# A change to a kernel

A Trainium2 kernel in raw Bass. Each change is traced through the code before it is run; then its result is given, and at the end why.

## The inputs

From the reference program:

~~~python
kernel_name = 'mk_vit_tower_d1_tok_img1024_r4_e19257'
~~~

The reference program's inputs, by name, type and shape:

~~~text
x: float32 [32, 3, 64, 64]
L0_tok_W: float32 [256, 768]
L0_tok_b: float32 [256]
L0_tok_pos_emb: float32 [16, 256]
L0_attn_W_kqv: float32 [256, 768]
L0_attn_b_kqv: float32 [768]
L0_attn_W_proj: float32 [256, 256]
L0_attn_b_proj: float32 [256]
L0_attn_slopes: float32 [16]
L0_ffn_fast_b: float32 [16, 16]
L0_ffn_w_fc: float32 [1024, 256]
L0_ffn_w_proj: float32 [256, 1024]
L0_ffn_u: float32 [1024, 16]
L0_ffn_v: float32 [16, 256]
L0_ffn_gate: float32 []
~~~

## The kernel

This version passes the check below. Parts that the changes do not touch are left out, as marked.

~~~python
from contextlib import ExitStack
import numpy as np
import concourse.bass as bass
from concourse import mybir
F32 = mybir.dt.float32
F32R = mybir.dt.float32r
BF16 = mybir.dt.bfloat16
ALU = mybir.AluOpType
ACT = mybir.ActivationFunctionType
AX = mybir.AxisListType
P = 128
IMAGES, CH, IMG, PATCH = 32, 3, 64, 16
SIDE = IMG // PATCH
S = SIDE * SIDE
TOK = IMAGES * S
FEAT = CH * PATCH * PATCH
E = 256
H, D = 16, 16
HID, RANK = 1024, 16
KF, KE, KH = FEAT // P, E // P, HID // P
HALVES = 2
HT = TOK // HALVES
# ... lines 23 to 25 left out
HPG = P // D
GRP = H // HPG
# ... lines 28 to 35 left out
FOLD = 4 * 2 * RANK
# ... lines 37 to 45 left out
C_KB = C_QB + GRP
C_VB = C_KB + GRP
C_END = C_VB + GRP
def build_program(nc, head, pos, tail, consts, w_q, w_k, w_v, w_fc, w_mlp, w_proj, proj_bias, u_t0, v_t0,
                  fb, out_t):
    with ExitStack() as ctx:
        def sb(name, shape, dt=F32):
            return ctx.enter_context(nc.sbuf_tensor(name, shape, dt))
        def sem(name):
            return ctx.enter_context(nc.semaphore(name))
        psum = ctx.enter_context(nc.psum_tensor("psum", [P, 8, 512], F32))
        bank = [psum[:, i, :] for i in range(8)]
# ... lines 58 to 61 left out
        kqv_sb = sb("kqv_sb", [P, 3, KE, E])
        proj_sb = sb("proj_sb", [P, KE, E])
        proj_bias_sb = sb("proj_bias_sb", [P, E])
        fc_sb = sb("fc_sb", [P, KH, E])
        mlp_sb = sb("mlp_sb", [P, KE, HID])
        u_sb = sb("u_sb", [RANK, HID])
        v_sb = sb("v_sb", [P, KE, RANK])
        fb_sb = sb("fb_sb", [RANK, RANK])
# ... lines 70 to 78 left out
        k_bias = const_sb[:, C_KB:C_KB + GRP]
# ... lines 80 to 82 left out
        table_junk = sb("table_junk", [P, 1])
        eps_sb = sb("eps_sb", [P, 1])
# ... lines 85 to 92 left out
        fc_sum = sb("fc_sum", [P, KH])
        mlp_sum = sb("mlp_sum", [P, KE])
        fc_scale = sb("fc_scale", [P, 4, KH])
        mlp_scale = sb("mlp_scale", [P, 3, KE])
        abs_junk = sb("abs_junk", [P, E], BF16)
        fc_tern = sb("fc_tern", [P, KH, E], BF16)
        mlp_tern = sb("mlp_tern", [P, KE, HID], BF16)
        fc_t = sb("fc_t", [P, KE, HID], F32R)
# ... lines 101 to 103 left out
        u_t = sb("u_t", [FOLD, HID], F32R)
        h1 = sb("h1", [P, BLOCKS, E])
        h2 = h1
# ... lines 107 to 115 left out
        k_sb = sb("k_sb", [P, HALVES, GRP, HT])
        k_spread = sb("k_spread", [P, HALVES, SCORES, QUAD, S])
        v_sb2 = sb("v_sb2", [P, HALVES, BH, E])
# ... lines 119 to 125 left out
        y_duo = sb("y_duo", [P, 2, GRP * BH, PPB, PAIR])
        yt = sb("yt", [P, HALVES, GRP, HT])
        h2_t = sb("h2_t", [P, HALVES, KE, HT])
        low_t = sb("low_t", [FOLD, HALVES, HT], F32R)
        RING = 3
        relu = head_sb[:, :, :].rearrange("p k t -> p (k t)")[:, 0:RING * 512].rearrange(
            "p (r a t) -> p r a t", r=RING, a=2)
        sq = kqv_sb[:, :, :, :].rearrange("p w k n -> p (w k n)").rearrange("p (r a t) -> p r a t", r=RING, a=2)
        sq_hi = sb("sq_hi", [P, RING, 2, HT], F32R)
        sq_lo = sb("sq_lo", [P, RING, 2, HT], F32R)
        out_sb = tail_sb[:, :, :, :].rearrange("p b k t -> p (b k t)")[:, 0:HALVES * KE * HT].rearrange(
            "p (f m t) -> p f m t", f=HALVES, m=KE)
        tok_ps = [bank[b][:, 0:E] for b in range(BLOCKS)]
        zt_ps = [bank[4], bank[5]]
        q_ps = [bank[6], bank[3]]
# ... lines 141 to 158 stand in the diff
        const_in = sem("const_in")
# ... lines 160 to 166 stand in the diff
        warm_set = sem("warm_set")
        eps_set = sem("eps_set")
        q_zero = sem("q_zero")
        posb_done = sem("posb_done")
        identr_done = sem("identr_done")
        identbf_done = sem("identbf_done")
        alibi_step = sem("alibi_step")
        q_w_hi, k_w_hi, v_w_hi = sem("q_w_hi"), sem("k_w_hi"), sem("v_w_hi")
# ... lines 175 to 180 stand in the diff
        fc_cmp = sem("fc_cmp")
# ... lines 182 to 187 stand in the diff
        mlpt_turned = sem("mlpt_turned")
        mlpt_ready = sem("mlpt_ready")
        uf_done = sem("uf_done")
        u_step = sem("u_step")
        ut_turned = sem("ut_turned")
        ut_ready = sem("ut_ready")
# ... lines 194 to 196 left out
        var1 = sem("var1")
        std1 = sem("std1")
# ... lines 199 to 203 left out
        zt_lo_ready = sem("zt_lo_ready")
        q_done = sem("q_done")
        k_done = sem("k_done")
        v_done = sem("v_done")
        q_copied = sem("q_copied")
        k_copied = sem("k_copied")
        k_spread_act = sem("k_spread_act")
        k_spread_dve = sem("k_spread_dve")
# ... lines 212 to 215 left out
        shift_ready = sem("shift_ready")
# ... lines 217 to 225 left out
        h2_ready = sem("h2_ready")
# ... lines 227 to 234 left out
        h2t_turned = sem("h2t_turned")
        h2t_ready = sem("h2t_ready")
        low_done = sem("low_done")
        low_hi_ready = sem("low_hi_ready")
        low_ready = sem("low_ready")
        fc_done = sem("fc_done")
        relu_ready = sem("relu_ready")
        sq_ready = sem("sq_ready")
        sq_hi_ready = sem("sq_hi_ready")
        sq_lo_ready = sem("sq_lo_ready")
# ... lines 245 to 247 left out
        block = ctx.enter_context(nc.Block())
        WARM_PRODUCTS = 14
        STEPS = KH // 2
# ... lines 251 to 256 stand in the diff
                if k == LAST:
                    sp.dma_start(pos_sb[:, :, :], pos).then_inc(pos_in, 16)
                sp.dma_start(head_sb[:, k, :], head[:, k, :]).then_inc(head_in[k], 16)
# ... lines 260 to 277 stand in the diff
                    sp.wait_ge(out_ready, f * KE + m + 1)
                    sp.dma_start(out_t[m * P:(m + 1) * P, f * HT:(f + 1) * HT],
                                 out_sb[:, f, m, :]).then_inc(out_done, 16)
            sp.wait_ge(out_done, 16 * HALVES * KE)
        @block.tensor
        def _(pe):
            def embed(k, b):
                lhs = head_sb[:, k, b * P:(b + 1) * P] if b < BH else tail_sb[:, b - BH, k, :]
                return pe.matmul(tok_ps[b], lhs, head_sb[:, k, HT:HT + E], start=k == 0, stop=k == KF - 1)
            def turn(f, src, dst, ready, signal):
                for b in range(BH):
                    pe.wait_ge(ready, f * BH + b + 1)
                    for k in range(KE):
                        mm = pe.transpose(dst[:, k * HT + b * P:k * HT + (b + 1) * P],
                                          src[:, f * BH + b, k * P:(k + 1) * P], ident)
                mm.then_inc(signal, 1)
            def qkv(f, which, ps, w_hi, w_lo, signal):
# ... lines 295 to 297 left out
                pe.wait_ge(zt_lo_ready, f + 1)
                for g in range(GRP):
                    c = slice(g * P, (g + 1) * P)
# ... lines 301 to 305 left out
                mm.then_inc(signal, 1)
            def query(f):
                qkv(f, Q, q_ps, q_w_hi, q_w_lo, q_done)
            def key(f):
                qkv(f, K, k_ps, k_w_hi, k_w_lo, k_done)
            def value(f):
                pe.wait_ge(v_w_hi, 1)
                pe.wait_ge(v_w_lo, 1)
                pe.wait_ge(zt_hi_ready, f + 1)
                pe.wait_ge(zt_lo_ready, f + 1)
                for b in range(BH):
                    t = slice(b * P, (b + 1) * P)
                    for k in range(KE):
                        hi, lo = kqv_hi[:, V, k, :], kqv_lo[:, V, k, :]
                        for i, (part, w) in enumerate(((zt_hi, hi), (zt_hi, lo), (zt_lo, hi))):
                            mm = pe.matmul(v_ps[f][:, b * E:(b + 1) * E], part[f][:, k, t], w,
                                           start=k == 0 and i == 0, stop=k == KE - 1 and i == 2)
                mm.then_inc(v_done, 1)
            def score_bias(f):
                pe.wait_ge(alibi_step, 4)
                pe.wait_ge(identr_done, 1)
                for r in range(2):
                    for i, part in enumerate((alibi_hi, alibi_lo)):
                        bias = part[:, r * HPG:(r + 1) * HPG, :].rearrange("p (o h) s -> p o (h s)", o=1)
                        pe.matmul(s_ps[f][:, r, :], ident_r[:, :], bias.broadcast_to([P, BH, HPG * S]),
                                  start=i == 0, stop=False, skip_group_check=True)
# ... lines 332 to 339 stand in the diff
                        c = (b * GRP + g) * QUAD * S
                        for j in range(PPB):
                            n = b * PPB + j
                            for i in range(2):
                                for r in range(2):
                                    rows = slice(r * 64, (r + 1) * 64)
# ... lines 346 to 351 left out
            def values(f):
                pe.wait_ge(v_copied, f + 1)
                for b in range(BH):
                    pe.wait_ge(pt_ready, f * BH + b + 1)
                    for g in range(GRP):
                        for i in range(QUAD):
# ... lines 358 to 360 left out
                            for j in range(PPB):
                                keys = slice(j * PAIR, (j + 1) * PAIR)
# ... lines 363 to 367 left out
            def project(f):
                pe.wait_ge(proj_in, 16)
                pe.wait_ge(yt_ready, f + 1)
                for b in range(BH):
                    for g in range(GRP):
                        mm = pe.matmul(o_ps[f * BH + b], yt[:, f, g, b * P:(b + 1) * P], proj_sb[:, g, :],
# ... lines 374 to 380 stand in the diff
                mm.then_inc(uf_done, 1)
            def turn_u():
                pe.wait_ge(u_step, 6)
                for i in range(2):
                    for m in range(4):
                        mm = pe.transpose(ut_ps[i][:, m * P:(m + 1) * P],
                                          u_fold[:, 4 * i + m, :, :, :, :].bitcast(F32), ident)
                    mm.then_inc(ut_turned, 1)
            def turn_fc(i):
                pe.wait_ge(identbf_done, 1)
                pe.wait_ge(fc_ternary, KH // 2 * (i + 1))
                for k in range(KE):
                    for m in range(4):
                        c = (k * 4 + m) * P
                        mm = pe.transpose(fct_ps[i][:, c:c + P], fc_tern[:, 4 * i + m, k * P:(k + 1) * P],
                                          ident_bf[:, :])
                mm.then_inc(fct_turned, 1)
            def turn_mlp():
                pe.wait_ge(mlp_ternary, KE)
                for i in range(2):
                    for m in range(4):
                        for o in range(KE):
                            c = (m * KE + o) * P
                            mm = pe.transpose(mlpt_ps[i][:, c:c + P],
# ... lines 405 to 415 left out
            def hidden_main(f, j):
                n = f * STEPS + j
                pe.wait_ge(fct_ready, j // 2 + 1)
# ... lines 419 to 425 left out
            def hidden_low(f, j):
                pe.wait_ge(ut_ready, 2)
                pe.wait_ge(low_ready, f + 1)
# ... lines 429 to 437 left out
            def mlp_out(f, j):
                n = f * STEPS + j
                pe.wait_ge(sq_hi_ready, n + 1)
                pe.wait_ge(sq_lo_ready, n + 1)
                last = j == STEPS - 1
# ... lines 443 to 454 left out
            for _ in range(WARM_PRODUCTS):
                pe.matmul(bank[7][:, 0:HT], warm[:, 0:P], warm[:, :], start=True, stop=True)
# ... lines 457 to 471 left out
                embed(k, 3)
            pe.wait_ge(const_in, 16)
            turn(0, z, zt_ps[0], z1_ready, zt_turned)
# ... lines 475 to 534 stand in the diff
        @block.scalar
        def _(act):
            act.wait_ge(eps_set, 1)
            nc.scalar.activation(table_junk[:, :], eps_sb[:, :], ACT.Sqrt)
            def norm_std(b, which, var_ready, std_ready):
                act.wait_ge(var_ready, b + 1)
                nc.scalar.activation(std[:, which, b:b + 1], mv[:, which, b, 1:2], ACT.Sqrt,
                                     bias=eps_sb[:, 0:1]).then_inc(std_ready, 1)
            def weight_high(which, arrived, ready):
                act.wait_ge(arrived, 16)
                nc.scalar.activation(kqv_hi[:, which, :, :], kqv_sb[:, which, :, :], ACT.Copy).then_inc(ready, 1)
            def copy_out(dst, src, turned, count, ready):
                act.wait_ge(turned, count)
                nc.scalar.activation(dst, src, ACT.Copy).then_inc(ready, 1)
            def fc_sums(tiles):
                for m in tiles:
                    act.wait_ge(fc_in[m // (KH // 2)], 16)
                    if m > 0:
                        act.wait_ge(fc_summed, m)
                    nc.scalar.activation(abs_junk[:, :], fc_sb[:, m, :], ACT.Abs,
                                         accum_out=fc_sum[:, m:m + 1]).then_inc(fc_summed, 1)
            def mlp_sums(o):
                act.wait_ge(mlp_in[o], 16)
                if o > 0:
                    act.wait_ge(mlp_summed, o)
                nc.scalar.activation(mlp_tern[:, 0, :], mlp_sb[:, o, :], ACT.Abs,
                                     accum_out=mlp_sum[:, o:o + 1]).then_inc(mlp_summed, 1)
            def query_copy(f):
                act.wait_ge(const_in, 16)
                act.wait_ge(q_zero, 1)
                act.wait_ge(q_done, f + 1)
                for g in range(GRP):
                    src = q_ps[f][:, g * HT:(g + 1) * HT].rearrange("p (n i s) -> p n i s", i=2, s=S)
# ... lines 568 to 579 stand in the diff
                for h in heads:
                    last = nc.scalar.activation(k_spread[:, f, :, h, :], src, ACT.Copy, scale=quad_mask[:, h:h + 1])
                last.then_inc(k_spread_act, 1)
            def exponentials(f):
                act.wait_ge(shift_ready, f + 1)
                nc.scalar.activation(prob[:, f, :, :], shifted[:, f, :, :], ACT.Exp,
                                     scale=float(D) ** -0.5).then_inc(prob_ready, 1)
            def value_copy(f):
                act.wait_ge(v_done, f + 1)
                nc.scalar.activation(v_sb2[:, f, :, :], v_ps[f].rearrange("p (b e) -> p b e", b=BH),
                                     ACT.Copy).then_inc(v_copied, 1)
            def duo_rows(f):
                act.wait_ge(y_done, f + 1)
                if f > 0:
                    act.wait_ge(yt_ready, f)
                src = y_ps[f].rearrange("p j (c h q) -> p j c h q", h=2, q=PAIR)
                for h in range(2):
                    nc.scalar.activation(y_duo[:, h, :, :, :].rearrange("p c j q -> p j c q"),
# ... lines 598 to 639 stand in the diff
            def squares(n):
                f, j = divmod(n, STEPS)
                if n >= RING:
                    act.wait_ge(sq_ready, n - RING + 1)
                act.wait_ge(fc_done, n + 1)
                for a in range(2):
                    m = 2 * j + a
                    nc.scalar.activation(relu[:, n % RING, a, :], FCB[n][:, a * HT:(a + 1) * HT],
                                         ACT.Relu, scale=fc_scale[:, 0, m:m + 1]).then_inc(relu_ready, 1)
                if n >= RING:
                    act.wait_ge(mlp_step, n - RING + 1)
                act.wait_ge(relu_ready, 2 * n + 2)
                nc.scalar.activation(sq_hi[:, n % RING, :, :], relu[:, n % RING, :, :],
                                     ACT.Square).then_inc(sq_hi_ready, 1)
# ... lines 654 to 666 stand in the diff
            copy_out(h2_t[:, 1, :, :], h2t_ps[1][:, :], h2t_turned, 2, h2t_ready)
            for n in range(STEPS, HALVES * STEPS):
                squares(n)
        @block.vector
# ... lines 671 to 676 stand in the diff
                                  ALU.max).then_inc(scaled, 1)
                dve.wait_ge(scaled, 1)
                dve.tensor_scalar(scale[:, 1, :], scale[:, 0, :], 0.5, None, ALU.mult).then_inc(scaled, 1)
                dve.tensor_scalar(scale[:, 2, :], scale[:, 0, :], -0.5, None, ALU.mult).then_inc(scaled, 1)
            def fc_below(tiles):
                dve.wait_ge(fc_scaled, 3)
# ... lines 683 to 688 stand in the diff
                                         ALU.is_gt, ALU.subtract).then_inc(ready, 1)
            def fc_ternaries(tiles):
                for m in tiles:
                    if m < FC_DVE:
                        ternary(fc_sb, fc_scale, fc_tern, m, fc_cmp_dve, m + 1, fc_ternary)
                    else:
                        ternary(fc_sb, fc_scale, fc_tern, m, fc_cmp, m - FC_DVE + 1, fc_ternary)
            def stats(b, which, hidden_state, src, other, src_done, h_sem, bn_sem, var_sem):
                dve.wait_ge(src_done, b + 1)
                dve.tensor_tensor(hidden_state[:, b, :], src, other, ALU.add).then_inc(h_sem, 1)
                dve.wait_ge(h_sem, b + 1)
                dve.bn_stats(bn6[:, which, b, :], hidden_state[:, b, :]).then_inc(bn_sem, 1)
                dve.wait_ge(bn_sem, b + 1)
                dve.bn_aggr(mv[:, which, b, :], bn6[:, which, b, :]).then_inc(var_sem, 1)
            def normalise(b, which, hidden_state, std_sem, rstd_sem, z_sem):
                dve.wait_ge(std_sem, b + 1)
                dve.reciprocal(rstd[:, which, b:b + 1], std[:, which, b:b + 1]).then_inc(rstd_sem, 1)
                dve.wait_ge(rstd_sem, b + 1)
                dve.tensor_scalar(z[:, b, :], hidden_state[:, b, :], mv[:, which, b, 0:1], rstd[:, which, b:b + 1],
                                  ALU.subtract, ALU.mult).then_inc(z_sem, 1)
            def stats1(b):
                stats(b, 0, h1, tok_ps[b], posb, tok_done, h1_ready, bn1, var1)
# ... lines 711 to 717 left out
            def low_part(dst, src, hi, count, hi_ready, signal):
                dve.wait_ge(hi_ready, count)
                dve.tensor_tensor(dst, src, hi.bitcast(F32), ALU.subtract).then_inc(signal, 1)
# ... lines 721 to 726 left out
            def key_copy(f):
                dve.wait_ge(k_done, f + 1)
                dve.tensor_tensor(k_sb[:, f, :, :], k_ps[f].rearrange("p (g t) -> p g t", g=GRP),
                                  k_bias.rearrange("p (g o) -> p g o", o=1).broadcast_to([P, GRP, HT]),
                                  ALU.add).then_inc(k_copied, 1)
            def key_spread(f, heads):
                dve.wait_ge(k_copied, f + 1)
                src = k_sb[:, f, :, :].rearrange("p g (n s) -> p (g n) s", s=S)
                for h in heads:
                    last = dve.tensor_scalar(k_spread[:, f, :, h, :], src, quad_mask[:, h:h + 1], None, ALU.mult)
                last.then_inc(k_spread_dve, 1)
            def per_row(t, f):
                return t[:, f, :].rearrange("p (n o) -> p n o", o=1).broadcast_to([P, SCORES, S])
            def softmax_shift(f):
                dve.wait_ge(s_done, f + 1)
                rows_ = s_ps[f].rearrange("p r (n s) -> p r n s", s=S)
                max_ = smax[:, f, :].rearrange("p (r n o) -> p r n o", r=2, o=1)
                dve.tensor_reduce(max_[:, :, :, 0], rows_, AX.X, ALU.max).then_inc(max_ready, 1)
                dve.wait_ge(max_ready, f + 1)
                dve.tensor_tensor(shifted[:, f, :, :].rearrange("p (r n) s -> p r n s", r=2), rows_,
                                  max_.broadcast_to([P, 2, SCORES // 2, S]), ALU.subtract).then_inc(shift_ready, 1)
            def softmax_sum(f):
                dve.wait_ge(prob_ready, f + 1)
                dve.tensor_reduce(ssum[:, f, :], prob[:, f, :, :], AX.X, ALU.add).then_inc(sum_ready, 1)
                dve.wait_ge(sum_ready, f + 1)
                dve.reciprocal(srec[:, f, :], ssum[:, f, :]).then_inc(recip_ready, 1)
            def softmax_divide(f):
                dve.wait_ge(recip_ready, f + 1)
                if f > 0:
                    dve.wait_ge(pt_ready, BH * f)
                for i in range(2):
                    dve.scalar_tensor_tensor(prob_n[:, :, i, :], prob[:, f, :, :], img_mask[:, i:i + 1],
                                             per_row(srec, f), ALU.mult, ALU.mult).then_inc(norm_ready, 1)
                dve.wait_ge(norm_ready, 2 * f + 2)
                src = prob_n[:, :, :, :].rearrange("p (r b h) i s -> p r b h (i s)", r=2, b=BH)
                for b in range(BH):
                    dve.transpose(prob_t[:, f, :, b, :, :], src[:, :, b, :, :]).then_inc(pt_ready, 1)
            def rows_sum(f):
                dve.wait_ge(duo_ready, 2 * f + 2)
                for g in range(GRP):
                    even, odd = (y_duo[:, h, g * BH:(g + 1) * BH, :, :].rearrange("p c j q -> p (c j q)")
                                 for h in range(2))
                    last = dve.scalar_tensor_tensor(yt[:, f, g, :], even, v_bias[:, g:g + 1], odd, ALU.add, ALU.add)
                last.then_inc(yt_ready, 1)
            def low_rank_factors():
                dve.wait_ge(uf_done, 1)
                dve.reciprocal(fc_scale[:, 3, :], fc_scale[:, 0, :]).then_inc(u_step, 1)
                dve.wait_ge(u_step, 1)
                recip = fc_scale[:, 3, :].rearrange("p (m o) -> p m o", o=1).broadcast_to([P, KH, RANK])
                dve.scalar_tensor_tensor(u_scaled[:, :, :], uf_ps.rearrange("p (m r) -> p m r", r=RANK), gate, recip,
                                         ALU.mult, ALU.mult).then_inc(u_step, 1)
            def low_low(f):
                dve.wait_ge(low_hi_ready, f + 1)
                rows = slice(FOLD // 2, FOLD)
                dve.tensor_tensor(low_t[rows, f, :], low_ps[f][rows, :], low_t[rows, f, :].bitcast(F32),
                                  ALU.subtract).then_inc(low_ready, 1)
            def result(f, m):
# ... lines 784 to 787 left out
                dve.wait_ge(h2t_ready, f + 1)
                dve.scalar_tensor_tensor(out_sb[:, f, m, :], mlp_ps[f][m], mlp_scale[:, 0, m:m + 1],
                                         h2_t[:, f, m, :], ALU.mult, ALU.add).then_inc(out_ready, 1)
            def square(n):
                r = n % RING
                dve.wait_ge(relu_ready, 2 * n + 2)
                dve.tensor_tensor(sq[:, r, :, :], relu[:, r, :, :], relu[:, r, :, :], ALU.mult).then_inc(sq_ready, 1)
            def square_low(n):
                r = n % RING
                if n >= RING:
                    dve.wait_ge(mlp_step, n - RING + 1)
                dve.wait_ge(sq_ready, n + 1)
                low_part(sq_lo[:, r, :, :], sq[:, r, :, :], sq_hi[:, r, :, :], n + 1, sq_hi_ready, sq_lo_ready)
# ... lines 801 to 803 left out
            normalise1(0)
            normalise1(1)
            stats1(2)
# ... lines 807 to 845 stand in the diff
            for n in range(STEPS, HALVES * STEPS):
                square(n)
                square_low(n)
# ... lines 849 to 854 left out
        def _(pool):
            pool.memset(q_pad[:, :, :, :, :], 0.0).then_inc(q_zero, 1)
            pool.wait_ge(pos_in, 16)
            pool.tensor_tensor(posb, pos_sb[:, 0, :], pos_sb[:, 1, :], ALU.add).then_inc(posb_done, 1)
            def bias_tables():
# ... lines 860 to 866 left out
                pool.tensor_tensor(alibi[:, :, :], alibi[:, :, :], neg_, ALU.add).then_inc(alibi_step, 1)
                pool.wait_ge(alibi_step, 2)
                pool.tensor_scalar(alibi_hi[:, :, :], alibi[:, :, :], 1.0, 1.0, ALU.mult,
                                   ALU.mult).then_inc(alibi_step, 1)
                pool.wait_ge(alibi_step, 3)
# ... lines 872 to 878 stand in the diff
            def residual(f):
                pool.wait_ge(proj_bias_in, 16)
                pool.wait_ge(z1_ready, BH * (f + 1))
                rows_ = h1[:, f * BH:(f + 1) * BH, :]
                pool.tensor_tensor(rows_, rows_, proj_bias_sb[:, :].rearrange("p (o e) -> p o e", o=1).broadcast_to(
                    [P, BH, E]), ALU.add).then_inc(residual_ready, 1)
            def key_spread(f, heads):
                pool.wait_ge(k_copied, f + 1)
                src = k_sb[:, f, :, :].rearrange("p g (n s) -> p (g n) s", s=S)
                for h in heads:
                    last = pool.tensor_scalar(k_spread[:, f, :, h, :], src, quad_mask[:, h:h + 1], 1.0,
                                              ALU.mult, ALU.mult)
                last.then_inc(k_spread_pool, 1)
            def square(n):
                r = n % RING
                pool.wait_ge(relu_ready, 2 * n + 2)
                pool.tensor_tensor(sq[:, r, :, :], relu[:, r, :, :], relu[:, r, :, :],
                                   ALU.mult).then_inc(sq_ready, 1)
            def below(w, scale, dst, tiles, scaled, signal):
                pool.wait_ge(scaled, 3)
                for m in tiles:
# ... lines 900 to 906 stand in the diff
                pool.tensor_tensor(lo, v_sb[:, :, :], hi.bitcast(F32), ALU.subtract).then_inc(fold_step, 1)
                pool.wait_ge(fold_step, 2)
                for i in range(1, 4):
                    last = pool.tensor_scalar(v_fold[:, :, i, :, :], v_fold[:, :, 0, :, :].bitcast(F32), 1.0, 1.0,
                                              ALU.mult, ALU.mult)
                last.then_inc(fold_step, 1)
            def hidden_factors():
                hi, lo = u_fold[:, :, 0, 0, 0, :], u_fold[:, :, 0, 1, 0, :]
                pool.wait_ge(u_step, 2)
                pool.tensor_scalar(hi, u_scaled[:, :, :], 1.0, 1.0, ALU.mult, ALU.mult).then_inc(u_step, 1)
                pool.wait_ge(u_step, 3)
                pool.tensor_tensor(lo, u_scaled[:, :, :], hi.bitcast(F32), ALU.subtract).then_inc(u_step, 1)
                pool.wait_ge(u_step, 4)
                pool.tensor_scalar(u_fold[:, :, 0, :, 1, :], u_fold[:, :, 0, :, 0, :].bitcast(F32), 1.0, 1.0,
                                   ALU.mult, ALU.mult).then_inc(u_step, 1)
                pool.wait_ge(u_step, 5)
# ... lines 923 to 936 stand in the diff
    p = np.arange(P)
    key, query = np.arange(S)[None, :], (p % S)[:, None]
    seen = key <= query
# ... lines 940 to 944 left out
    c[:, C_REL:C_REL + S] = D ** 0.5 * np.where(seen, key - query, 0)
    c[:, C_NEG:C_NEG + S] = np.where(seen, 0.0, D ** 0.5 * NEG_INF)
    return c
def kernel(x, L0_tok_W, L0_tok_b, L0_tok_pos_emb, L0_attn_W_kqv, L0_attn_b_kqv, L0_attn_W_proj,
# ... lines 949 to 957 left out
    w_k, w_q, w_v = (by_partition(w) for w in np.split(a(L0_attn_W_kqv), 3, axis=1))
    b_k, b_q, b_v = (b.reshape(GRP, P) for b in np.split(a(L0_attn_b_kqv), 3))
# ... lines 960 to 987 left out
~~~

## The check

Each version is built for the chip and then run in the instruction-level simulator with its race detector on. The run must end, and the outputs must be finite and agree with the reference within bounds. A version can fail by a data race, a semaphore race, a deadlock, NaN or inf, wrong values, a read of memory that it has not written, or a refusal by the build. The simulator fills memory that was never written with NaN and refuses most reads of bytes that still belong to an earlier tile.

## Change 1, to the kernel above

~~~diff
--- before.py
+++ after.py
@@ -141,18 +141,18 @@
         k_ps = [bank[7], bank[7]]
         v_ps = [bank[0], bank[6]]
         s_ps = [psum[:, 1:3, 0:HT], psum[:, 4:6, 0:HT]]
-        uf_ps = bank[7][:, 0:KH * RANK]
+        uf_ps = bank[4][:, 0:KH * RANK]
         y_ps = [psum[:, 0:4, 0:HT], psum[:, 4:8, 0:HT]]
-        o_ps = [bank[b][:, 0:E] for b in (6, 7, 6, 7)]
-        fct_ps = [bank[i][:, :].bitcast(BF16) for i in (0, 5)]
-        ut_ps = [bank[1], bank[2]]
-        mlpt_ps = [bank[i][:, :].bitcast(BF16) for i in (4, 5)]
-        z2t_ps = [bank[3], bank[4]]
-        h2t_ps = [bank[3], bank[4]]
-        low_ps = [bank[2][:, 0:HT], bank[5][:, 0:HT]]
-        FCB = [bank[i] for i in (0, 1, 2, 0, 6, 7, 5, 1)]
-        mlp_ps = [[bank[3][:, m * HT:(m + 1) * HT] for m in range(KE)],
-                  [bank[2][:, 0:HT], bank[0][:, 0:HT]]]
+        o_ps = [bank[b][:, 0:E] for b in (0, 1, 4, 5)]
+        fct_ps = [bank[i][:, :].bitcast(BF16) for i in (6, 7)]
+        ut_ps = [bank[4], bank[5]]
+        mlpt_ps = [bank[i][:, :].bitcast(BF16) for i in (6, 7)]
+        z2t_ps = [bank[2], bank[3]]
+        h2t_ps = [bank[6], bank[6]]
+        low_ps = [bank[3][:, 0:HT], bank[4][:, 0:HT]]
+        FCB = [bank[i] for i in (0, 1, 2, 0, 5, 1, 2, 0)]
+        mlp_ps = [[bank[7][:, m * HT:(m + 1) * HT] for m in range(KE)],
+                  [bank[3][:, 0:HT], bank[6][:, 0:HT]]]
         head_in = [sem(f"head_in{i}") for i in range(KF)]
         pos_in = sem("pos_in")
         tail_in = [sem(f"tail_in{i}") for i in range(BH)]
@@ -160,7 +160,7 @@
         q_in, k_in, v_in = sem("q_in"), sem("k_in"), sem("v_in")
         fc_in = [sem(f"fc_in{i}") for i in range(2)]
         mlp_in = [sem(f"mlp_in{i}") for i in range(KE)]
-        small_in = sem("small_in")
+        small_in, v0_in = sem("small_in"), sem("v0_in")
         proj_in = sem("proj_in")
         proj_bias_in = sem("proj_bias_in")
         out_done = sem("out_done")
@@ -175,6 +175,7 @@
         q_w_lo, k_w_lo, v_w_lo = sem("q_w_lo"), sem("k_w_lo"), sem("v_w_lo")
         fold_step = sem("fold_step")
         fc_summed = sem("fc_summed")
+        fc_summed_dve = sem("fc_summed_dve")
         fc_scaled = sem("fc_scaled")
         mlp_summed = sem("mlp_summed")
         mlp_scaled = sem("mlp_scaled")
@@ -182,6 +183,7 @@
         fc_cmp_dve = sem("fc_cmp_dve")
         fc_ternary = sem("fc_ternary")
         mlp_cmp = sem("mlp_cmp")
+        mlp_cmp_dve = sem("mlp_cmp_dve")
         mlp_ternary = sem("mlp_ternary")
         fct_turned = sem("fct_turned")
         fct_ready = sem("fct_ready")
@@ -251,6 +253,7 @@
         LAST = KF - 2
         Q, K, V = 0, 1, 2
         FC_DVE = 4
+        FC_ACT = 4
         @block.sync
         def _(sp):
             for k in range(KF):
@@ -260,18 +263,18 @@
             sp.dma_start(tail_sb[:, 0, :, :], tail[:, 0, :, :]).then_inc(tail_in[0], 16)
             sp.dma_start(const_sb[:, :], consts).then_inc(const_in, 16)
             sp.dma_start(tail_sb[:, 1, :, :], tail[:, 1, :, :]).then_inc(tail_in[1], 16)
+            sp.dma_start(kqv_sb[:, K, :, :], w_k).then_inc(k_in, 16)
             sp.dma_start(kqv_sb[:, Q, :, :], w_q).then_inc(q_in, 16)
-            sp.dma_start(kqv_sb[:, K, :, :], w_k).then_inc(k_in, 16)
             sp.dma_start(kqv_sb[:, V, :, :], w_v).then_inc(v_in, 16)
             for i in range(2):
                 half = slice(i * KH // 2, (i + 1) * KH // 2)
                 sp.dma_start(fc_sb[:, half, :], w_fc[:, half, :]).then_inc(fc_in[i], 16)
+            sp.dma_start(u_sb[:, :], u_t0).then_inc(small_in, 16)
+            sp.dma_start(fb_sb[:, :], fb).then_inc(small_in, 16)
             sp.dma_start(proj_bias_sb[:, :], proj_bias.broadcast_to([P, E])).then_inc(proj_bias_in, 16)
-            sp.dma_start(u_sb[:, :], u_t0).then_inc(small_in, 16)
-            sp.dma_start(v_sb[:, :, :], v_t0).then_inc(small_in, 16)
-            sp.dma_start(fb_sb[:, :], fb).then_inc(small_in, 16)
             for o in range(KE):
                 sp.dma_start(mlp_sb[:, o, :], w_mlp[:, o, :]).then_inc(mlp_in[o], 16)
+            sp.dma_start(v_sb[:, :, :], v_t0).then_inc(v0_in, 16)
             sp.dma_start(proj_sb[:, :, :], w_proj).then_inc(proj_in, 16)
             for f in range(HALVES):
                 for m in range(KE):
@@ -332,8 +335,7 @@
             def scores(f):
                 pe.wait_ge(q_copied, f + 1)
                 pe.wait_ge(k_spread_act, f + 1)
-                if f == 0:
-                    pe.wait_ge(k_spread_dve, 1)
+                pe.wait_ge(k_spread_dve, f + 1)
                 pe.wait_ge(k_spread_pool, f + 1)
                 for b in range(BH):
                     for g in range(GRP):
@@ -374,7 +376,8 @@
                                        start=g == 0, stop=g == GRP - 1)
                     mm.then_inc(o_done, 1)
             def fold_u():
-                pe.wait_ge(small_in, 48)
+                pe.wait_ge(small_in, 32)
+                pe.wait_ge(zt_lo_ready, 1)
                 for m in range(KH):
                     mm = pe.matmul(uf_ps[:, m * RANK:(m + 1) * RANK], u_sb[:, m * P:(m + 1) * P], fb_sb[:, :],
                                    start=True, stop=True)
@@ -475,60 +478,63 @@
             for k in range(2, KF):
                 mm = embed(k, 3)
             mm.then_inc(tok_done, 1)
+            key(0)
             query(0)
-            key(0)
             turn(1, z, zt_ps[1], z1_ready, zt_turned)
             value(0)
+            fold_u()
             score_bias(0)
             scores(0)
-            query(1)
             pe.wait_ge(k_copied, 1)
             key(1)
+            query(1)
             pe.wait_ge(q_copied, 1)
             value(1)
-            pe.wait_ge(k_copied, 2)
-            fold_u()
-            values(0)
+            pe.wait_ge(u_step, 2)
             score_bias(1)
             scores(1)
-            pe.wait_ge(u_step, 2)
+            pe.wait_ge(shift_ready, 1)
+            pe.wait_ge(q_copied, 2)
+            values(0)
             pe.wait_ge(v_copied, 2)
+            turn_fc(0)
+            pe.wait_ge(k_copied, 2)
+            turn_fc(1)
+            pe.wait_ge(shift_ready, 2)
+            turn_u()
             project(0)
-            turn_fc(0)
-            pe.wait_ge(shift_ready, 2)
-            turn_fc(1)
-            turn_u()
+            pe.wait_ge(fct_ready, 2)
             pe.wait_ge(ut_ready, 2)
+            values(1)
             turn(0, z, z2t_ps[0], z2_ready, z2t_turned)
             low_rank(0)
             hidden_main(0, 0)
             hidden_main(0, 1)
             hidden_low(0, 0)
             hidden_low(0, 1)
-            pe.wait_ge(fct_ready, 2)
-            values(1)
-            turn(0, h2, h2t_ps[0], h2_ready, h2t_turned)
             hidden(0, 2)
             project(1)
             turn_mlp()
             pe.wait_ge(relu_ready, 2)
             hidden(0, 3)
-            pe.wait_ge(h2t_ready, 1)
+            pe.wait_ge(mlpt_ready, 1)
+            turn(0, h2, h2t_ps[0], h2_ready, h2t_turned)
             pe.wait_ge(mlpt_ready, 2)
             mlp_out(0, 0)
             turn(1, z, z2t_ps[1], z2_ready, z2t_turned)
             mlp_out(0, 1)
             low_rank(1)
+            pe.wait_ge(h2t_ready, 1)
             turn(1, h2, h2t_ps[1], h2_ready, h2t_turned)
             mlp_out(0, 2)
             hidden(1, 0)
             mlp_out(0, 3)
             hidden(1, 1)
-            pe.wait_ge(relu_ready, 8)
+            pe.wait_ge(h2t_ready, 2)
             mlp_out(1, 0)
-            pe.wait_ge(low_ready, 2)
             hidden(1, 2)
             mlp_out(1, 1)
+            pe.wait_ge(relu_ready, 8)
             hidden(1, 3)
             mlp_out(1, 2)
             mlp_out(1, 3)
@@ -568,12 +574,6 @@
                     last = nc.scalar.activation(q_pad[:, f, g * PAIRS_H:(g + 1) * PAIRS_H, 0:4:3, :], src,
                                                 ACT.Identity, bias=q_bias[:, g:g + 1])
                 last.then_inc(q_copied, 1)
-            def key_copy(f):
-                act.wait_ge(k_done, f + 1)
-                for g in range(GRP):
-                    last = nc.scalar.activation(k_sb[:, f, g, :], k_ps[f][:, g * HT:(g + 1) * HT],
-                                                ACT.Identity, bias=k_bias[:, g:g + 1])
-                last.then_inc(k_copied, 1)
             def key_spread(f, heads):
                 act.wait_ge(k_copied, f + 1)
                 src = k_sb[:, f, :, :].rearrange("p g (n s) -> p (g n) s", s=S)
@@ -598,42 +598,38 @@
                                          src[:, :, :, h, :], ACT.Copy,
                                          scale=duo_mask[:, h:h + 1]).then_inc(duo_ready, 1)
             norm_std(0, 0, var1, std1)
+            weight_high(K, k_in, k_w_hi)
+            norm_std(1, 0, var1, std1)
             weight_high(Q, q_in, q_w_hi)
-            norm_std(1, 0, var1, std1)
-            weight_high(K, k_in, k_w_hi)
             weight_high(V, v_in, v_w_hi)
             copy_out(zt_hi[0][:, :, :], zt_ps[0][:, :], zt_turned, 1, zt_hi_ready)
-            fc_sums(range(0, 1))
             norm_std(2, 0, var1, std1)
-            fc_sums(range(1, 3))
+            fc_sums(range(0, 2))
             norm_std(3, 0, var1, std1)
+            key_spread(0, (0,))
             query_copy(0)
-            fc_sums(range(3, 5))
-            key_spread(0, (0,))
             copy_out(zt_hi[1][:, :, :], zt_ps[1][:, :], zt_turned, 2, zt_hi_ready)
+            fc_sums(range(2, FC_ACT))
             value_copy(0)
-            fc_sums(range(5, KH))
             nc.scalar.activation(table_junk[:, :], eps_sb[:, :], ACT.Exp)
+            mlp_sums(0)
             exponentials(0)
+            mlp_sums(1)
             query_copy(1)
-            key_copy(1)
-            key_spread(1, (0,))
+            key_spread(1, (0, 1))
+            value_copy(1)
+            exponentials(1)
+            fct = [fct_ps[i].rearrange("p (k c) -> p k c", k=KE) for i in range(2)]
+            duo_rows(0)
+            copy_out(fc_t[:, :, 0:512], fct[0], fct_turned, 1, fct_ready)
+            copy_out(fc_t[:, :, 512:1024], fct[1], fct_turned, 2, fct_ready)
+            for i in range(2):
+                copy_out(u_t[:, i * 512:(i + 1) * 512], ut_ps[i], ut_turned, i + 1, ut_ready)
             nc.scalar.activation(table_junk[:, :], eps_sb[:, :], ACT.Sqrt)
-            value_copy(1)
-            mlp_sums(0)
-            duo_rows(0)
-            mlp_sums(1)
             norm_std(0, 1, var2, std2)
             norm_std(1, 1, var2, std2)
-            nc.scalar.activation(table_junk[:, :], eps_sb[:, :], ACT.Exp)
-            exponentials(1)
-            fct = [fct_ps[i].rearrange("p (k c) -> p k c", k=KE) for i in range(2)]
-            copy_out(fc_t[:, :, 0:512], fct[0], fct_turned, 1, fct_ready)
-            for i in range(2):
-                copy_out(u_t[:, i * 512:(i + 1) * 512], ut_ps[i], ut_turned, i + 1, ut_ready)
+            duo_rows(1)
             copy_out(z2t_hi[0][:, :, :], z2t_ps[0][:, :], z2t_turned, 1, z2t_hi_ready)
-            copy_out(fc_t[:, :, 512:1024], fct[1], fct_turned, 2, fct_ready)
-            nc.scalar.activation(table_junk[:, :], eps_sb[:, :], ACT.Sqrt)
             def low_high(f):
                 act.wait_ge(low_done, f + 1)
                 nc.scalar.activation(low_t[:, f, :], low_ps[f], ACT.Copy).then_inc(low_hi_ready, 1)
@@ -654,13 +650,12 @@
             low_high(0)
             squares(0)
             squares(1)
-            duo_rows(1)
-            copy_out(h2_t[:, 0, :, :], h2t_ps[0][:, :], h2t_turned, 1, h2t_ready)
-            squares(2)
             for i in range(2):
                 copy_out(mlp_t[:, 4 * i:4 * i + 4, :], mlpt_ps[i], mlpt_turned, i + 1, mlpt_ready)
             norm_std(2, 1, var2, std2)
             norm_std(3, 1, var2, std2)
+            squares(2)
+            copy_out(h2_t[:, 0, :, :], h2t_ps[0][:, :], h2t_turned, 1, h2t_ready)
             squares(3)
             copy_out(z2t_hi[1][:, :, :], z2t_ps[1][:, :], z2t_turned, 2, z2t_hi_ready)
             low_high(1)
@@ -671,6 +666,10 @@
         def _(dve):
             dve.memset(warm[:, :], 0.0).then_inc(warm_set, 1)
             dve.memset(eps_sb[:, :], EPS).then_inc(eps_set, 1)
+            def fc_sums(tiles):
+                dve.wait_ge(fc_in[1], 16)
+                dve.tensor_reduce(fc_sum[:, tiles], fc_sb[:, tiles, :], AX.X, ALU.add,
+                                  apply_absolute_value=True).then_inc(fc_summed_dve, 1)
             def scales(sums, scale, n, length, summed, scaled):
                 dve.wait_ge(summed, n)
                 dve.tensor_scalar(scale[:, 0, :], sums[:, :], 1.0 / length, EPS, ALU.mult,
@@ -683,6 +682,10 @@
                 for m in tiles:
                     dve.tensor_scalar(fc_tern[:, m, :], fc_sb[:, m, :], fc_scale[:, 2, m:m + 1], None,
                                       ALU.is_lt).then_inc(fc_cmp_dve, 1)
+            def mlp_below(o):
+                dve.wait_ge(mlp_scaled, 3)
+                dve.tensor_scalar(mlp_tern[:, o, :], mlp_sb[:, o, :], mlp_scale[:, 2, o:o + 1], None,
+                                  ALU.is_lt).then_inc(mlp_cmp_dve, 1)
             def ternary(w, scale, tern, m, cmp, count, ready):
                 dve.wait_ge(cmp, count)
                 dve.scalar_tensor_tensor(tern[:, m, :], w[:, m, :], scale[:, 1, m:m + 1], tern[:, m, :],
@@ -807,39 +810,44 @@
             zt_low(0)
             normalise1(2)
             stats1(3)
+            key_copy(0)
             normalise1(3)
-            key_copy(0)
             key_spread(0, (2, 3))
             zt_low(1)
-            scales(fc_sum, fc_scale, KH, E, fc_summed, fc_scaled)
+            fc_sums(slice(FC_ACT, KH))
+            dve.wait_ge(fc_summed_dve, 1)
+            scales(fc_sum, fc_scale, FC_ACT, E, fc_summed, fc_scaled)
             fc_below(range(0, FC_DVE))
             softmax_shift(0)
+            low_rank_factors()
             softmax_sum(0)
+            key_copy(1)
             softmax_divide(0)
-            low_rank_factors()
+            key_spread(1, (3,))
             fc_ternaries(range(0, 4))
+            scales(mlp_sum, mlp_scale, KE, HID, mlp_summed, mlp_scaled)
+            softmax_shift(1)
+            mlp_below(1)
+            softmax_sum(1)
+            softmax_divide(1)
             rows_sum(0)
-            softmax_shift(1)
+            fc_ternaries(range(4, KH))
             stats2(0)
             stats2(1)
             normalise2(0)
             normalise2(1)
-            scales(mlp_sum, mlp_scale, KE, HID, mlp_summed, mlp_scaled)
-            fc_ternaries(range(4, KH))
+            ternary(mlp_sb, mlp_scale, mlp_tern, 0, mlp_cmp, 1, mlp_ternary)
+            ternary(mlp_sb, mlp_scale, mlp_tern, 1, mlp_cmp_dve, 1, mlp_ternary)
+            rows_sum(1)
             z2t_low(0)
-            softmax_sum(1)
-            softmax_divide(1)
             low_low(0)
-            square_low(0)
-            ternary(mlp_sb, mlp_scale, mlp_tern, 0, mlp_cmp, 1, mlp_ternary)
-            square_low(1)
-            ternary(mlp_sb, mlp_scale, mlp_tern, 1, mlp_cmp, 2, mlp_ternary)
-            rows_sum(1)
-            square_low(2)
             stats2(2)
             stats2(3)
+            square_low(0)
             normalise2(2)
             normalise2(3)
+            square_low(1)
+            square_low(2)
             square_low(3)
             z2t_low(1)
             low_low(1)
@@ -872,7 +880,7 @@
                 pool.tensor_tensor(alibi_lo[:, :, :], alibi[:, :, :], alibi_hi[:, :, :].bitcast(F32),
                                    ALU.subtract).then_inc(alibi_step, 1)
             bias_tables()
-            for which, hi_ready, signal in ((Q, q_w_hi, q_w_lo), (K, k_w_hi, k_w_lo), (V, v_w_hi, v_w_lo)):
+            for which, hi_ready, signal in ((K, k_w_hi, k_w_lo), (Q, q_w_hi, q_w_lo), (V, v_w_hi, v_w_lo)):
                 pool.wait_ge(hi_ready, 1)
                 pool.tensor_tensor(kqv_lo[:, which, :, :], kqv_sb[:, which, :, :],
                                    kqv_hi[:, which, :, :].bitcast(F32), ALU.subtract).then_inc(signal, 1)
@@ -900,7 +908,7 @@
                     pool.tensor_scalar(dst[:, m, :], w[:, m, :], scale[:, 2, m:m + 1], None,
                                        ALU.is_lt).then_inc(signal, 1)
             def value_factors():
-                pool.wait_ge(small_in, 48)
+                pool.wait_ge(v0_in, 16)
                 hi, lo = v_fold[:, :, 0, 0, :], v_fold[:, :, 0, 1, :]
                 pool.tensor_scalar(hi, v_sb[:, :, :], 1.0, 1.0, ALU.mult, ALU.mult).then_inc(fold_step, 1)
                 pool.wait_ge(fold_step, 1)
@@ -923,14 +931,14 @@
                 pool.tensor_scalar(u_fold[:, :, 1, :, :, :].rearrange("p m a b r -> p m (a b r)"),
                                    u_fold[:, :, 0, :, :, :].rearrange("p m a b r -> p m (a b r)").bitcast(F32),
                                    1.0, 1.0, ALU.mult, ALU.mult).then_inc(u_step, 1)
+            key_spread(0, (1,))
             residual(0)
             residual(1)
-            key_spread(0, (1,))
             value_factors()
             below(fc_sb, fc_scale, fc_tern, range(FC_DVE, KH), fc_scaled, fc_cmp)
-            key_spread(1, (1, 2, 3))
+            key_spread(1, (2,))
             hidden_factors()
-            below(mlp_sb, mlp_scale, mlp_tern, range(KE), mlp_scaled, mlp_cmp)
+            below(mlp_sb, mlp_scale, mlp_tern, range(1), mlp_scaled, mlp_cmp)
             for n in range(STEPS):
                 square(n)
 def shape_constants():
~~~

### Trace

1. Hunks in order.
- PSUM map: uf, o, fct, ut, mlpt, z2t, h2t, low, FCB and mlp move to other banks.
- New semaphores: `v0_in`, `fc_summed_dve`, `mlp_cmp_dve`; `FC_ACT = 4`.
- Sync queue: K is loaded before Q; u and fb count on `small_in`, v on `v0_in`.
- PE: `scores` waits `k_spread_dve` for both halves; `fold_u` waits `small_in` 32 and `zt_lo_ready` 1; the main order is rewritten.
- ACT: `key_copy` is removed and the order rewritten.
- DVE: `fc_sums` and `mlp_below` are added; the `square_low` calls move behind the mlp ternaries and `stats2(2)`, `stats2(3)`.
- Pool: K before Q; `value_factors` waits `v0_in`; head spreads are split anew; mlp `below` covers only tile 0.

2. Are the scale sums complete before use? ACT sums tiles 0..3, giving `fc_summed` 4. DVE reduces `fc_sb[:, 4:8, :]` into `fc_sum[:, 4:8]` after `fc_in[1]`, which is the second half. `scales` runs after waits on `fc_summed_dve` 1 and `fc_summed` 4, so all 8 columns are written. The `[P,4,256]` to `[P,4]` reduction over X has matching shapes.

3. mlp comparisons: ACT uses `mlp_tern[:, 0, :]` as junk in both sums. DVE waits `mlp_summed` 2 before raising `mlp_scaled`, and Pool's `below` waits `mlp_scaled` 3. Tile 1 is written by `mlp_below(1)`, and its ternary waits `mlp_cmp_dve` 1. Nothing reads an unwritten tile.

4. Small loads: u and fb bring `small_in` to 32, so only both together meet the wait. v has its own 16. `u_step` gets 1 and 2 from DVE and then 3 to 6 from Pool, each behind the previous value; `turn_u` waits 6. No stray increment appears.

5. PSUM, first part. `fold_u` in bank 4 follows `zt_lo_ready` 1, after both readers of `zt_ps[0]`. `score_bias(1)` in banks 4 and 5 follows `u_step` 2 and, through `key(1)`, `zt_lo_ready` 2. `key(1)` reuses bank 7 after `k_copied` 1; `value(1)` reuses bank 6 after `q_copied` 1. `values(0)` takes banks 0 to 3 behind `v_copied` 1, `shift_ready` 1 and `q_copied` 2. `turn_fc` takes 6 behind `v_copied` 2 and 7 behind `k_copied` 2. `turn_u` takes 4 and 5 behind `shift_ready` 2.

6. PSUM, second part. `project(0)` in 0 and 1 waits `yt_ready` 1, after the duo reads. `values(1)` in 4 to 7 follows `fct_ready` 2 and `ut_ready` 2. FCB 0 and 1 follow `z2_ready` 2, hence `stats2(0)` and `stats2(1)`. `turn_mlp` in 6 and 7 follows `project(1)`, thus `yt_ready` 2. `turn(0, h2, ...)` in 6 follows `mlpt_ready` 1; `mlp_out(0, 0)` in 7 follows `mlpt_ready` 2. `hidden(0, 3)` in bank 0 follows `relu_ready` 2. In the second half, bank 6 waits on `h2t_ready` 1 and then 2, and bank 0 on `relu_ready` 8. The waits inside `low_rank` are left out; the reuse of banks 2 and 3 after z2t rests partly on them.

7. Is there a cycle? DVE `softmax_shift(1)` needs `scores(1)`, which needs ACT's `query_copy(1)` and `key_spread(1, (0, 1))`, Pool's spread and DVE's own; all stand earlier. `rows_sum(0)` needs `values(0)`, which PE issues before `turn_fc(1)`, and that one needs ternaries 4..7 after `rows_sum(0)`. ACT's `duo_rows(1)` needs `values(1)`, ahead of the z2 turn. `square_low(0)` needs `squares(0)` and Pool's `square(0)`; both can run. No cycle appears.

8. `square_low` has moved, so the ring `sq` (RING = 3) needs a check. Trips n = 0, 1, 2 use slots 0, 1, 2; n = 3 returns to slot 0. Pool's `square(3)` waits only `pool.wait_ge(relu_ready, 2 * n + 2)`, that is 8, and writes `sq[:, 0]`. DVE's `square_low(0)` reads `sq[:, 0]` in `low_part(sq_lo[:, r, :, :], sq[:, r, :, :], ...)`. What makes the write follow the read?

9. `relu_ready` 8 comes from the second Relu of `squares(3)`. Before it ACT waits `sq_ready` 1, which is Pool's own `square(0)`, and `fc_done` 4. The wait `act.wait_ge(mlp_step, n - RING + 1)` stands after the Relu instructions, so it guards `sq_hi` and not the `relu_ready` increment.

10. Does `fc_done` 4 carry the order? `hidden(0, 3)` follows `turn_mlp`, which waits `mlp_ternary` 2. In the old DVE order `square_low(0)` and `square_low(1)` both preceded the second mlp ternary, so `mlp_ternary` 2 stood behind the slot 0 read on the DVE's strict FIFO queue (so the Trainium skill's PSUM page describes it). In the new order both ternaries come before `rows_sum(1)`, well ahead of `square_low(0)`. That edge is gone.

11. Other edges into `squares(3)`: ACT runs the `mlp_t` copies, `norm_std(2, 1)`, `norm_std(3, 1)`, `squares(2)` and the `h2_t[0]` copy first. `norm_std(3, 1)` needs `var2` 4, from `stats2(3)`, which DVE issues just before `square_low(0)`, not after. `squares(2)` needs `fc_done` 3. The h2 copy needs `h2t_turned` 1, and that turn stands before `mlp_out(0, 0)`, the first PE wait on `sq_lo_ready`. Pool's previous trips wait only on `relu_ready`. None of the printed edges passes through `square_low(0)`.

12. Later slots: n = 4 and above are squared on DVE itself, each behind `relu_ready` 2n + 2 and so behind `fc_done` n + 1. PE issues the `hidden` calls behind those counts only after `mlp_out(0, 2)` and later ones, whose `sq_lo_ready` waits cover each slot's earlier read, and Pool stops at n = 3, so slot 0 is the only exposed one. In likely timing `square_low(0)` runs soon after `stats2(3)`, while ACT still has two norms, `squares(2)` and a copy to do; values would probably come out right, yet no semaphore orders the pair.

13. Forecast: the bank map and the slot-free waits hold where printed, and deadlock is not expected. The fault met first is the unordered write of `sq[:, 0]` by Pool's `square(3)` against DVE's read in `square_low(0)`, a data race for the detector. The remaining doubt is whether the detector judges by ordering or by actual overlap in time.

Verdict before the run: it fails with a data race (chance of passing: 23 in 100).

### Result

The version failed with a data race.

~~~text
RaceCondition: Single-core race (core 0)
WRITE(kqv_sb) without proper synchronization with prior op READ(kqv_sb) which is DVE instruction #92, but this WRITE is only synchronized with DVE instructions through #91.
Prior Instruction I-1162 : DVE TensorTensor wait:S[sq_hi_ready]>=1 out=[dt.float32r@sq_lo_set:[[1536, 128], [1, 512]]] in=[dt.float32@kqv_sb_set:[[1536, 128], [1, 512]], dt.float32@sq_hi_set:[[1536, 128], [1, 512]]] op=AluOpType.subtract  update:S[sq_lo_ready]++1
Current Instruction I-1282 :  PL TensorTensor wait:S[relu_ready]>=8 out=[dt.float32@kqv_sb_set:[[1536, 128], [1, 512]]] in=[dt.float32@head_sb_set:[[3072, 128], [1, 512]], dt.float32@head_sb_set:[[3072, 128], [1, 512]]] op=AluOpType.mult  update:S[sq_ready]++1
~~~

## Trying a fix

Steps 8 to 11 found it. Instruction I-1282 is Pool's `square(3)`, released by `relu_ready` 8; I-1162 is `square_low(0)`, DVE instruction #92. Both touch slot 0 of `sq`, which lies in `kqv_sb`, and Pool is ordered only through #91. Pool's write needs `sq_lo_ready` 1.

~~~diff
--- before.py
+++ after.py
@@ -900,4 +900,6 @@
             def square(n):
                 r = n % RING
+                if n >= RING:
+                    pool.wait_ge(sq_lo_ready, n - RING + 1)
                 pool.wait_ge(relu_ready, 2 * n + 2)
                 pool.tensor_tensor(sq[:, r, :, :], relu[:, r, :, :], relu[:, r, :, :],
~~~

Only n = 3 takes the new wait, and `sq_lo_ready` 1 is raised by the very read that must come first. No cycle appears: `square_low(0)` needs only `sq_ready` 1 and `sq_hi_ready` 1, and the earlier DVE work does not need `square(3)`. Later increments of `sq_lo_ready` come from DVE after the counted one. The remaining doubt is a second fault hidden behind the first, perhaps in the left-out bodies of `low_rank` or `mlp_out`. Chance of passing: 87 in 100.

The patched version passed the check.

The run confirms that the wait closes the race and leaves no other fault the check can see; the patched version was not run on a chip. It cures the fault and adds no order beyond it: only `square(3)` on Pool waits, giving up the unsafe overlap with `square_low(0)`. Moving `square_low(0)` ahead of `stats2(3)` would likely also order the pair through `norm_std(3, 1)`; that was not run.

## Why change 1 failed

The message sets the rule: a write must be ordered by semaphores after another engine's earlier read of the same bytes. Before the change several edges carried it. `mlp_ternary` 2 was one. `yt_ready` 2, for which `project(1)` waits, was another, since `rows_sum(1)` stood behind `square_low(0)`. The waits of `norm_std(2, 1)` and `norm_std(3, 1)` did so too, since `stats2(2)` and `stats2(3)` stood behind `square_low(0)`. The new DVE order puts all of their sources ahead of the read.

A chip is exposed too: the Trainium skill's architecture page says engines run in parallel and synchronise only through semaphores. An early `square(3)` could spoil `sq_lo`.

The trace in hindsight. Steps 8 to 11 decided it. Step 11's `stats2(3)`, "just before `square_low(0)`, not after", is the step that rules out the norm chain.

Step 12's "ACT still has two norms" is a guess at timing that the code does not fix: `norm_std(2, 1)` needs only `var2` 3 from `stats2(2)`, so of the two norms `stats2(3)` is sure to hold back only `norm_std(3, 1)`, and with it `squares(2)` and the copy, which stand behind it on ACT.

Step 13's doubt is settled: the message judges by synchronisation, not overlap. Step 6 rested partly on left-out waits for banks 2 and 3; the patched version keeps that bank map and passed the simulator. That values "would probably come out right" is not run.

To carry over. When a change moves a ring slot's reader, or the slot's next writer on another engine, follow the waits ahead of that writer back to their increments, and check that at least one of them still comes after the read.
